# A change to a kernel

A Trainium2 kernel in raw Bass. Each change is traced through the code before it is run; then its result is given, and at the end why.

## The inputs

From the reference program:

~~~python
kernel_name = 'mk_gnn_preln_d1_gnn_r8_358d78'
_drawn_inputs = setup_inputs
def setup_inputs(seed: int=0):
    np.random.seed(seed)
    _w = jnp.asarray
    def _rec_inputs():
        import jax
        import jax.numpy as jnp
        _gk = jax.random.key(seed)
        x = -4.129e-05 + 1 * jax.random.normal(jax.random.fold_in(_gk, 1), (6250, 128), jnp.float32)
        src = jax.random.randint(jax.random.fold_in(_gk, 2), (200000,), 0, 6250, jnp.int32)
        dst = jax.random.randint(jax.random.fold_in(_gk, 3), (200000,), 0, 6250, jnp.int32)
        _o = jnp.argsort(dst, stable=True)
        src = src[_o]
        dst = dst[_o]
        edge_type_16 = jax.random.randint(jax.random.fold_in(_gk, 12), (200000,), 0, 16, jnp.int32)
        return (x, src, dst, edge_type_16)
    x, src, dst, edge_type_16 = _rec_inputs()
    def _L0_gnn_setup():
        import jax, jax.numpy as jnp
        import numpy as np
        N_NODES = 6250
        N_REL = 16
        EMB = 128
        N_BASES = 16
        N_EDGES = 125000
        key = jax.random.key(seed)
        ks = jax.random.split(key, 9)
        src = jax.random.randint(ks[0], (N_EDGES,), 0, N_NODES)
        rel = jax.random.randint(ks[1], (N_EDGES,), 0, N_REL)
        dst = jax.random.randint(ks[2], (N_EDGES,), 0, N_NODES)
        embeddings = jax.random.normal(ks[3], (N_NODES, EMB), dtype=jnp.float32)
        tokeys = jax.random.normal(ks[4], (EMB, EMB), dtype=jnp.float32) / np.sqrt(EMB)
        toqueries = jax.random.normal(ks[5], (EMB, EMB), dtype=jnp.float32) / np.sqrt(EMB)
        relations = jax.random.normal(ks[6], (N_REL, EMB), dtype=jnp.float32)
        comps = jax.random.normal(ks[7], (N_REL, N_BASES), dtype=jnp.float32) / np.sqrt(N_BASES)
        bases_w = jax.random.normal(ks[8], (N_BASES, EMB, EMB), dtype=jnp.float32) / np.sqrt(EMB)
        return {'src': src, 'rel': rel, 'dst': dst, 'embeddings': embeddings, 'tokeys': tokeys, 'toqueries': toqueries, 'relations': relations, 'comps': comps, 'bases_w': bases_w}
    _L0_gnn_all = _L0_gnn_setup()
    _L0_gnn_in = {k: v for k, v in _L0_gnn_all.items() if k in ('tokeys', 'toqueries', 'relations', 'comps', 'bases_w')}
    del _L0_gnn_all
    return {'x': x, 'src': src, 'dst': dst, 'edge_type_16': edge_type_16, 'L0_gnn_tokeys': _L0_gnn_in['tokeys'], 'L0_gnn_toqueries': _L0_gnn_in['toqueries'], 'L0_gnn_relations': _L0_gnn_in['relations'], 'L0_gnn_comps': _L0_gnn_in['comps'], 'L0_gnn_bases_w': _L0_gnn_in['bases_w']}
def setup_inputs(seed=0):
    import zlib
    import numpy as np
    out = dict(_drawn_inputs(seed))
    spreads = {}
    factors = {}
    for name, (base, spread) in spreads.items():
        noise = np.random.default_rng([zlib.crc32(name.encode()), seed]).standard_normal(out[name].shape)
        drawn = base * np.exp(spread * noise) if base else spread * noise
        out[name] = jnp.asarray(drawn.astype(out[name].dtype))
    for name, factor in factors.items():
        out[name] = (out[name] * factor).astype(out[name].dtype)
    return out
~~~

## The kernel

This version passes the check below. Parts that the changes do not touch are left out, as marked.

~~~python
from contextlib import ExitStack
import concourse.bass as bass
from concourse import mybir
from concourse.alu_op_type import AluOpType as ALU
ACT = mybir.ActivationFunctionType
AX = mybir.AxisListType
F32 = mybir.dt.float32
F16 = mybir.dt.float16
BF16 = mybir.dt.bfloat16
I32 = mybir.dt.int32
P = 128
EMB = 128
EPS = 1e-5
def program(nc, x, src, dst, rel, tokeys, toqueries, relations, comps, bases_w, out):
    N = x.shape[0]
    E = src.shape[0]
    R = relations.shape[0]
    NBASE = comps.shape[1]
    assert R == 16 and NBASE == 16 and x.shape[1] == EMB
    NB = -(-N // P)
    LASTN = N - (NB - 1) * P
    EP = 125
    NCOL = E // EP
    TC = 32
    NCH = NCOL // TC
    assert E == EP * NCOL and NCOL == NCH * TC
    WIN = 128
    G = 36
    BCAP = G * P
    STRIDE = 2 * BCAP
    FLOOR = 32
    NREC = NB * STRIDE
    BIG = 2048.0
    SENT = N << 11
    ZROWS = N * R + 1
    Z = nc.dram_tensor("Z_messages", (ZROWS, EMB), F32, kind="Internal").ap()
    stream = nc.dram_tensor("bucket_streams", (NREC // P, P), F32, kind="Internal").ap()
    with ExitStack() as ctx:
        def sb(name, shape, dt):
            return ctx.enter_context(nc.sbuf_tensor(name, shape, dt))
        def sem(name):
            return ctx.enter_context(nc.semaphore(name))
        bank = [ctx.enter_context(nc.psum_tensor(f"bank{i}", [P, 512], F32)) for i in range(8)]
        arena = sb("arena", [P, 3 * G * EMB], F32)
        Q = P // NBASE
        bases = arena[:, 0:EMB * EMB // Q].rearrange("p (h j) -> p h j", j=EMB)
        Gbuf = [arena[:, p * G * EMB:(p + 1) * G * EMB].rearrange("p (k i) -> p k i", k=G) for p in range(2)]
        OW = arena[:, 2 * G * EMB:3 * G * EMB].rearrange("p (k n) -> p k n", k=G)
# ... lines 49 to 51 left out
        ZS = [stage[:, p * 2048:(p + 1) * 2048] for p in range(2)]
        OHS = [stage[0:EP, 4096 + p * 2048:4096 + (p + 1) * 2048].bitcast(F16)
               .rearrange("p (s t) -> p s t", s=WIN) for p in range(2)]
        OHN = [stage[:, p * G * 64:(p + 1) * G * 64].bitcast(BF16).rearrange("p (k n) -> p k n", k=G) for p in range(2)]
        HALF = NB * R // 2
        GCH = -(-NB * EMB // 512)
# ... lines 58 to 68 left out
        X = sb("X", [P, NB, EMB], F32)
# ... lines 70 to 81 left out
        identf = sb("identf", [P, P], F32)
        ident4k = sb("ident4k", [P, P], F32)
        ident16 = sb("ident16", [P, P], F16)
        identb = sb("identb", [P, P], BF16)
        before16 = sb("before16", [EP, EP], F16)
        ones16 = sb("ones16", [EP, 1], F16)
        OHB = [sb(f"OHB{p}", [EP, NB, TC], F16) for p in range(2)]
        SC = [sb(f"SC{p}", [EP, NB, TC], F16) for p in range(2)]
        PFS = sb("PFS", [EP, NB, TC], F16)
        M = sb("M", [EP, NB, TC], F16)
        COUNT = [sb(f"COUNT{p}", [NB, 1], F32) for p in range(2)]
        RK16 = sb("RK16", [EP, TC], F16)
        pay_all = sb("pay_all", [P, 2, TC * 2 * NB], F16)
        PAY = [pay_all[0:EP, p, :].rearrange("p (x b t) -> p x b t", t=TC, x=2) for p in range(2)]
        OHT = pay_all[:, :, :].rearrange("p a b -> p (a b)")[:, 0:G * P].bitcast(BF16)\
            .rearrange("p (k e) -> p k e", k=G)
        DS = [sb(f"DS{p}", [P, 2 * NB], F32) for p in range(2)]
        REC = [sb(f"REC{p}", [NB, WIN], F32) for p in range(2)]
        POS = sb("POS", [NB, NCH + 1], F32)
        LIM = sb("LIM", [NB, 1], F32)
        POSI = sb("POSI", [NB, 1], I32)
        MX = sb("MX", [NB, 1], F32)
        IDXW = [sb(f"IDXW{p}", [NB, 1], I32) for p in range(2)]
        wload = sb("wload", [P, 2, EMB], F32)
        rload = sb("rload", [R, EMB + NBASE], F32)
        KQT = sb("KQT", [P, 2, EMB], F32)
# ... lines 108 to 110 left out
        QI = sb("QI", [P, 2], I32)
# ... lines 112 to 114 left out
        WT = sb("WT", [P, R, EMB], F32)
        H = sb("H", [P, EMB], F32)
        HT = [sb(f"HT{p}", [P, P], F32) for p in range(2)]
        SO = sb("SO", [P, 2 * P], F32)
        PR = [sb(f"PR{p}", [P, P], F32) for p in range(2)]
        V = sb("V", [P, NB, R], F32)
        zrow = sb("zrow", [1, EMB], F32)
        NT = sb("NT", [NB, 6], F32)
        NTI = sb("NTI", [NB, 2], I32)
        ROWI = sb("ROWI", [1, 3 * NB + 1], I32)
        upto16 = sb("upto16", [NB, NB], F32)
        PARI = sb("PARI", [NB, 2], I32)
        RL = [sb(f"RL{p}", [G, P], F32) for p in range(2)]
        RI = sb("RI", [P, G], I32)
        IDX = [sb(f"IDX{p}", [P, G], I32) for p in range(2)]
        NLI = sb("NLI", [P, 2, G], I32)
        NLF = sb("NLF", [P, G], BF16)
        INV = sb("INV", [P, G], F32)
        RRF = sb("RRF", [P, G], BF16)
        OHR = [sb(f"OHR{p}", [P, G, R], BF16) for p in range(2)]
        WC = sb("WC", [P, 6, R], F32)
        W3 = sb("W3", [P, 3, R], BF16)
        M2 = sb("M2", [P, 9, 3, R], F32)
        O = [sb(f"O{p}", [P, EMB], F32) for p in range(2)]
        small = M2[0:EP, 0:4, :, :].rearrange("p k x r -> p (k x r)")
# ... lines 140 to 145 left out
        names = """const x_in w_in bases_in edges_in kq_t kq_sb wt_mm wt_sb comps_d edge edges_done
            stat varr stdd ln ohb scan pf pfread ncount own m_sum ohs idxw mx pos pay d_mm d_sb rec_mm rec_sb scat
            h th ht so_mm so_sb prod z_mm z_sb zst0 zst1 zrow v nt nt_mm nt_row marks_sb marks_st
            rl0 rl1 rl_t ri dec nlf idx inv rrf ohn ohr cnt w w3 tp oht lk m2 we ow gat0 gat1 acc o ost0 ost1
            pool_go pe_go iota_p
            g_edges g_prep g_mask g_cnt_mm g_counted g_idx g_rows g_turn_mm g_turned g_lk g_own g_msg
            g_sum_mm g_added g_out g_stored""".split()
# ... lines 153 to 156 left out
        ost = [s["ost0"], s["ost1"]]
        def over_t(ap, n):
            return ap.unsqueeze(2).broadcast_to([ap.shape[0], ap.shape[1], n])
        def over_b(ap, n):
            return ap.unsqueeze(1).broadcast_to([ap.shape[0], n, ap.shape[1]])
        PIECES = [(48, 49, 2, 128), (0, 16, 1, 0), (16, 32, 7, 0), (32, 48, 0, 0)]
        NCOUNT = bank[2][0:NB, 192:193]
        iotaP = bank[4][:, 0:P]
        WEP = bank[4][:, P:P + G]
        TPB = (6, 7, 5, 0, 1)
        LKB = (0, 1, 5, 6)
        CNT = bank[3][:, 64:64 + R]
        def run_steps(eng, step, last):
            for i in range(4):
                step(i, i % 2)
            with eng.Fori(2, (NB - 1) // 2) as j:
                step(j * 2, 0)
                step(j * 2 + 1, 1)
            for i in range(NB - 1, last + 1):
                step(i, i % 2)
        def dyn(i):
            return not isinstance(i, int)
# ... lines 179 to 194 left out
            def store_z(i, par, n=P):
                sp.wait_ge(s["z_sb"], i * 4 + 4)
                zr = Z[bass.ds(i * (P * R), n * R), :].rearrange("(p r) i -> p (r i)", r=R)
                sp.dma_start(zr, ZS[par][0:n, :]).then_inc(zst[par], 16)
# ... lines 199 to 206 left out
                def bucket(b, par):
                    if dyn(b) or b < NB:
                        if dyn(b) or b >= 2:
                            sp.wait_ge(s["rl_t"], b - 1)
                        sp.dma_start(RL[par][:, :], stream[bass.ds(b * (STRIDE // P), G), :]).then_inc(rl[par], 16)
                    if dyn(b) or b >= 2:
                        store_out(b - 2, par)
                def store_out(b, par, n=P):
                    sp.wait_ge(s["o"], b + 1)
                    sp.dma_start(out[bass.ds(b * P, n), :], O[par][0:n, :]).then_inc(ost[par], 16)
# ... lines 217 to 237 left out
        def _(pool):
# ... lines 239 to 258 left out
            g.iota(POSI[:], [[0, 1]], base=0, channel_multiplier=STRIDE)
            g.drain().then_inc(s["const"], 1)
            pool.wait_ge(s["const"], 2)
            g.tensor_copy(POS[:, 0:1], POSI[:])
            g.memset(restart[:, :, 0:1], 0.0)
# ... lines 264 to 270 left out
            g.affine_select(out=upto16[:], in_=upto16[:], compare_op=ALU.is_ge, fill=0.0, base=0,
                            pattern=[[1, NB]], channel_multiplier=-1)
            g.drain().then_inc(s["const"], 1)
            pool.wait_ge(s["const"], 3)
            g.tensor_scalar_add(LIM[:], POS[:, 0:1], float(BCAP)).then_inc(s["const"], 1)
            def scatter(i, par):
                pool.wait_ge(s["rec_sb"], i + 1)
                pool.wait_ge(s["idxw"], i + 1)
                if dyn(i) or i >= 1:
                    pool.wait_ge(s["scat"], i * 16)
                pool.sem_inc(s["pool_go"], 1)
                g.indirect_dma_start(stream, bass.IndirectOffsetOnAxis(IDXW[par][:, 0:1], 1), REC[par][:], None)\
                    .then_inc(s["scat"], 16)
            def key_query(i, par):
                pool.wait_ge(s["so_sb"], i + 1)
                if dyn(i) or i >= 2:
                    pool.wait_ge(s["rec_mm"], i - 1)
                g.tensor_tensor(PR[par][:], SO[:, 0:P], SO[:, P:2 * P], ALU.mult).then_inc(s["prod"], 1)
            def step(i, par):
                if dyn(i) or 1 <= i <= NB:
                    key_query(i - 1, 1 - par)
                if dyn(i) or 2 <= i:
                    scatter(i - 2, par)
# ... lines 294 to 313 left out
                    def tile(k):
                        g.indirect_dma_start(Gbuf[par][:, k, :], None, Z, bass.IndirectOffsetOnAxis(IDX[par][:, k:k + 1], 0))\
                            .then_inc(gat[par], 16)
                    def tail(k):
                        with pool.If(n > k):
                            tile(k)
                            if k + 1 < G:
                                tail(k + 1)
# ... lines 322 to 340 left out
        def _(dve):
            v = nc.vector
            cnt = {}
            def chain(ins, name):
                cnt[name] = cnt.get(name, 0) + 1
                ins.then_inc(s[name], 1)
                dve.wait_ge(s[name], cnt[name])
            dve.wait_ge(s["edges_in"], 48)
            SRC, DST, REL, A, B = raw
# ... lines 350 to 383 left out
            def bucket_onehot(i, par):
                if dyn(i) or i >= 2:
                    dve.wait_ge(s["m_sum"], i - 1)
                v.tensor_tensor(OHB[par][:], iotaB[:], over_b(q16[:, bass.ds(i * TC, TC)], NB), ALU.is_equal)\
                    .then_inc(s["ohb"], 1)
                dve.wait_ge(s["ohb"], i + 1)
                if dyn(i) or i >= 2:
                    dve.wait_ge(s["pf"], i * 4 - 4)
                v.tensor_tensor_scan(SC[par][:].rearrange("p b t -> p (b t)"),
                                     restart[:].rearrange("p b t -> p (b t)"),
                                     OHB[par][:].rearrange("p b t -> p (b t)"), 0.0, ALU.mult, ALU.add)\
                    .then_inc(s["scan"], 1)
            def payload(i, par):
                if dyn(i) or i >= 2:
                    dve.wait_ge(s["d_mm"], i - 1)
                for k, half in enumerate((hi16, lo16)):
                    v.tensor_tensor(PAY[par][:, k, :, :], OHB[par][:], over_b(half[:, bass.ds(i * TC, TC)], NB), ALU.mult)\
                        .then_inc(s["pay"], 1)
            def chunk_counts(i, par):
                dve.wait_ge(s["ncount"], i + 1)
                if dyn(i) or i >= 1:
                    dve.wait_ge(s["mx"], i)
                    dve.wait_ge(s["pos"], i)
                v.tensor_tensor(MX[:], COUNT[par][:], MX[:], ALU.max).then_inc(s["mx"], 1)
                v.scalar_tensor_tensor(out=POS[:, bass.ds(i + 1, 1)], in0=COUNT[par][:], scalar=POS[:, bass.ds(i, 1)],
                                       in1=LIM[:], op0=ALU.add, op1=ALU.min).then_inc(s["pos"], 1)
# ... lines 410 to 423 left out
            def normalise(i):
                if dyn(i) or i >= 1:
                    dve.wait_ge(s["th"], i)
                v.tensor_scalar(H[:], X[:, bass.ds(i, 1), :].rearrange("p a i -> p (a i)"), mv[:, bass.ds(i, 1), 0],
                                rstd[:, bass.ds(i, 1)], ALU.subtract, ALU.mult).then_inc(s["h"], 1)
            def window_index(i, par):
                if dyn(i) or i >= 2:
                    dve.wait_ge(s["scat"], i * 16 - 16)
                v.tensor_copy(IDXW[par][:], POS[:, bass.ds(i, 1)]).then_inc(s["idxw"], 1)
            def step(i, par):
                if dyn(i) or 2 <= i:
                    window_index(i - 2, par)
                if dyn(i) or i < NB:
                    normalise(i)
                if dyn(i) or i < NCH:
                    chunk_counts(i, par)
                if dyn(i) or i + 1 < NCH:
                    bucket_onehot(i + 1, 1 - par)
                if dyn(i) or i < NCH:
                    payload(i, par)
                if dyn(i) or i < NCH:
                    ranks(i, par)
# ... lines 446 to 450 left out
            v.tensor_copy(IDXW[NCH % 2][:], POS[:, NCH:NCH + 1]).then_inc(s["idxw"], 1)
            dve.wait_ge(s["mx"], NCH)
            chain(v.tensor_tensor(NT[:, 0:1], POS[:, NCH:NCH + 1], POS[:, 0:1], ALU.subtract), "nt")
            chain(v.tensor_scalar(NTI[:, 0:1], NT[:, 0:1], float(P - 1), None, ALU.add), "nt")
# ... lines 455 to 464 left out
            dve.wait_ge(s["nt_row"], 1)
            bad = dve.value_load(ROWI[0:1, 3 * NB:3 * NB + 1], min_val=0, max_val=16 * NB)
            with dve.If(bad < 1):
                def tables(b, par):
                    dve.wait_ge(s["rl_t"], b + 1)
                    if dyn(b) or b >= 1:
                        dve.wait_ge(s["dec"], b * 2)
                        dve.wait_ge(s["idx"], b)
                    v.tensor_copy(RI[:], bank[3][:, 0:G]).then_inc(s["ri"], 1)
                    dve.wait_ge(s["ri"], b + 1)
                    if dyn(b) or b >= 1:
                        dve.wait_ge(s["rrf"], b)
                    v.tensor_scalar(NLI[:, 0, :], RI[:], 127, None, ALU.bitwise_and).then_inc(s["dec"], 1)
                    v.tensor_scalar(NLI[:, 1, :], RI[:], 7, R - 1, ALU.logical_shift_right, ALU.bitwise_and)\
                        .then_inc(s["dec"], 1)
                    v.tensor_scalar(INV[:], RI[:], float(SENT), float(R), ALU.is_ge, ALU.mult).then_inc(s["inv"], 1)
                    dve.wait_ge(s["dec"], b * 2 + 2)
                    dve.wait_ge(s["inv"], b + 1)
                    if dyn(b) or b >= 1:
                        dve.wait_ge(s["ohn"], b)
                        dve.wait_ge(s["ohr"], b)
                    v.tensor_copy(NLF[:], NLI[:, 0, :]).then_inc(s["nlf"], 1)
                    v.tensor_tensor(RRF[:], NLI[:, 1, :], INV[:], ALU.add).then_inc(s["rrf"], 1)
                    dve.wait_ge(s["nlf"], b + 1)
                    dve.wait_ge(s["rrf"], b + 1)
                    if dyn(b) or b >= 2:
                        dve.wait_ge(s["ow"], b - 1)
                    v.tensor_tensor(OHR[par][:], over_b(iotaP[:, 0:R], G), over_t(RRF[:], R), ALU.is_equal)\
                        .then_inc(s["ohr"], 1)
                    v.tensor_tensor(OHN[par], over_b(iotaP, G), over_t(NLF[:], P), ALU.is_equal)\
                        .then_inc(s["ohn"], 1)
                def gather_index(b, par):
                    if dyn(b) or b >= 2:
                        dve.wait_ge(s["acc"], b - 1)
                    v.tensor_scalar(IDX[par][:], RI[:], 7, None, ALU.logical_shift_right).then_inc(s["idx"], 1)
                def weights(b, par):
                    dve.wait_ge(s["cnt"], b + 1)
                    vb = V[:, bass.ds(b, 1), :].rearrange("p a r -> p (a r)")
                    base = 7 * b
                    def link(ins, k):
                        ins.then_inc(s["w"], 1)
                        dve.wait_ge(s["w"], base + k)
                    link(v.tensor_scalar(WC[:, 0, :], CNT, 1.0, None, ALU.max), 1)
                    link(v.tensor_tensor(WC[:, 1, :], WC[:, 0, :], vb, ALU.mult), 2)
                    link(v.reciprocal(WC[:, 2, :], WC[:, 1, :]), 3)
                    link(v.tensor_tensor(WC[:, 3, :], WC[:, 2, :], vb, ALU.mult), 4)
                    if dyn(b) or b >= 1:
                        dve.wait_ge(s["lk"], b)
                    link(v.tensor_copy(W3[:, 0, :], WC[:, 3, :]), 5)
                    link(v.tensor_tensor(WC[:, 4, :], WC[:, 3, :], W3[:, 0, :], ALU.subtract), 6)
                    link(v.tensor_copy(W3[:, 1, :], WC[:, 4, :]), 7)
                    v.tensor_tensor(W3[:, 2, :], WC[:, 4, :], W3[:, 1, :], ALU.subtract).then_inc(s["w3"], 1)
                def edge_weights(b, par):
                    dve.wait_ge(s["lk"], b + 1)
                    for k in range(4):
                        if dyn(b) or b >= 1 or k >= 1:
                            dve.wait_ge(s["we"], b * 4 + k)
                        lk = bank[LKB[k]][:, 0:9 * 3 * R].rearrange("p (k x r) -> p k x r", x=3, r=R)
                        oh = OHR[par][:, 9 * k:9 * k + 9, :].unsqueeze(2).broadcast_to([P, 9, 3, R])
                        v.tensor_tensor(M2[:], lk, oh, ALU.mult).then_inc(s["m2"], 1)
                        dve.wait_ge(s["m2"], b * 4 + k + 1)
                        v.tensor_reduce(WEP[:, 9 * k:9 * k + 9], M2[:].rearrange("p k x r -> p k (x r)"), AX.X, ALU.add)\
                            .then_inc(s["we"], 1)
                def weighted_onehot(b, par):
                    dve.wait_ge(s["we"], b * 4 + 4)
                    if dyn(b) or b >= 1:
                        dve.wait_ge(s["acc"], b)
                    v.tensor_tensor(OW, OHN[par], over_t(WEP, P), ALU.mult).then_inc(s["ow"], 1)
                def finish(b, par):
                    dve.wait_ge(s["acc"], b + 1)
                    if dyn(b) or b >= 2:
                        dve.wait_ge(ost[par], out_total(b))
                    v.scalar_tensor_tensor(out=O[par][:], in0=bank[2][:, 0:EMB], scalar=0.0,
                                           in1=X[:, bass.ds(b, 1), :].rearrange("p a i -> p (a i)"), op0=ALU.max, op1=ALU.add)\
                        .then_inc(s["o"], 1)
                def stepb(b, par, o_total):
                    stored["o"] = o_total
                    if dyn(b) or b + 1 < NB:
                        tables(b + 1, 1 - par)
                    if dyn(b) or b < NB:
                        weights(b, par)
                    if dyn(b) or 1 <= b:
                        finish(b - 1, 1 - par)
                    if dyn(b) or b + 1 < NB:
                        gather_index(b + 1, 1 - par)
                    if dyn(b) or b < NB:
                        edge_weights(b, par)
                        weighted_onehot(b, par)
                stored = {}
                out_total = lambda b: stored["o"]
                for p in range(2):
                    dve.wait_ge(zst[p], 16 * ((NB + 1 - p) // 2))
                v.tensor_copy(iotaP, iotaN[:]).then_inc(s["iota_p"], 1)
                dve.wait_ge(s["iota_p"], 1)
                tables(0, 0)
                gather_index(0, 0)
                for b in range(2):
# ... lines 562 to 579 left out
                def masks(t, base):
                    v.tensor_scalar(gen_node, iotaN[0:EP, :], gen_nloc[:, bass.ds(t, 1)], None, ALU.is_equal)\
                        .then_inc(s["g_mask"], 1)
                    v.tensor_tensor(gen_bucket, iotaB[:, :, 0], q16[:, bass.ds(t, 1)].broadcast_to([EP, NB]), ALU.is_equal)\
                        .then_inc(s["g_mask"], 1)
                    v.tensor_scalar(gen_r, iotaN[0:EP, 0:R], gen_rel[:, bass.ds(t, 1)], None, ALU.is_equal)\
                        .then_inc(s["g_mask"], 1)
                    dve.wait_ge(s["g_mask"], base + 3)
                    v.tensor_tensor(gen_br, over_t(gen_bucket, R), over_b(gen_r, NB), ALU.mult).then_inc(s["g_mask"], 1)
                    dve.wait_ge(s["g_mask"], base + 4)
# ... lines 590 to 625 left out
        def _(act):
# ... lines 627 to 636 left out
            def relu_ht(i, par):
                act.wait_ge(s["th"], i + 1)
                if dyn(i) or i >= 2:
                    act.wait_ge(s["z_mm"], i * 4 - 4)
                a.activation(HT[par][:], bank[6][:, 0:P], ACT.Relu).then_inc(s["ht"], 1)
            def copy_prefix(i, par):
                for k, (b0, b1, pb, c0) in enumerate(PIECES):
                    act.wait_ge(s["pf"], i * 4 + k + 1)
                    if k == 0:
                        if dyn(i) or i >= 2:
                            act.wait_ge(s["mx"], i - 1)
                            act.wait_ge(s["pos"], i - 1)
                        a.copy(COUNT[par][:], NCOUNT).then_inc(s["ncount"], 1)
                        if dyn(i) or i >= 1:
                            act.wait_ge(s["own"], i)
                    a.copy(PFS[:, b0:b1, :].rearrange("p b t -> p (b t)"), bank[pb][0:EP, c0:c0 + (b1 - b0) * TC])\
                        .then_inc(s["pfread"], 1)
            def copy_so(i):
                act.wait_ge(s["so_mm"], i + 1)
                if dyn(i) or i >= 1:
                    act.wait_ge(s["prod"], i)
                a.copy(SO[:], bank[6][:, 0:2 * P]).then_inc(s["so_sb"], 1)
            def copy_d(i, par):
                act.wait_ge(s["d_mm"], i + 1)
                if dyn(i) or i >= 2:
                    act.wait_ge(s["rec_mm"], i - 1)
                a.copy(DS[par][:], bank[2][:, 0:2 * NB]).then_inc(s["d_sb"], 1)
            def copy_rec(i, par):
                act.wait_ge(s["rec_mm"], i + 1)
                if dyn(i) or i >= 2:
                    act.wait_ge(s["scat"], i * 16 - 16)
                a.activation(REC[par][:], bank[3][0:NB, 0:WIN], ACT.Copy, bias=BIG * 4097).then_inc(s["rec_sb"], 1)
                if dyn(i) or i < NB:
                    a.activation(V[:, bass.ds(i, 1), :].rearrange("p a r -> p (a r)"), bank[3][:, 256:256 + R],
                                 ACT.Exp, scale=1.0 / EMB).then_inc(s["v"], 1)
                else:
                    a.copy(stats[0:1, 0, 0:1], stats[0:1, 0, 1:2]).then_inc(s["v"], 1)
            def copy_z(i, par):
                for k in range(4):
                    act.wait_ge(s["z_mm"], i * 4 + k + 1)
                    if k == 0 and (dyn(i) or i >= 2):
                        act.wait_ge(zst[par], z_total(i))
                    a.copy(ZS[par][:, k * 512:(k + 1) * 512], bank[4 + k % 2][:, :]).then_inc(s["z_sb"], 1)
            tot = {}
            z_total = lambda i: tot["z"]
            def step(i, par, zt):
                tot["z"] = zt
                if dyn(i) or i < NCH:
                    copy_prefix(i, par)
                if dyn(i) or i < NB:
                    relu_ht(i, par)
                if dyn(i) or 1 <= i <= NCH:
                    copy_d(i - 1, 1 - par)
                if dyn(i) or i < NB:
                    copy_so(i)
                    copy_z(i, par)
                if dyn(i) or 2 <= i:
                    copy_rec(i - 2, par)
# ... lines 695 to 699 left out
            for i in range(NB - 1, NCH + 2):
                step(i, i % 2, (i // 2) * 16)
            act.wait_ge(s["nt_row"], 1)
            bad = act.value_load(ROWI[0:1, 3 * NB:3 * NB + 1], min_val=0, max_val=16 * NB)
            with act.If(bad < 1):
                def bucket(b, par):
                    act.wait_ge(s["tp"], b + 1)
                    if dyn(b) or b >= 1:
                        act.wait_ge(s["lk"], b)
                    for k in range(5):
                        n = min(8, G - 8 * k)
                        a.copy(OHT[:, 8 * k:8 * k + n, :].rearrange("p k e -> p (k e)"),
                               bank[TPB[k]][:, :].bitcast(BF16)[:, 0:n * P]).then_inc(s["oht"], 1)
                bucket(0, 0)
                bucket(1, 1)
                with act.Fori(1, (NB - 1) // 2) as j:
                    bucket(j * 2, 0)
                    bucket(j * 2 + 1, 1)
                bucket(NB - 1, 0)
            with act.If(bad > 0):
                with act.Fori(0, NCOL) as t:
                    act.wait_ge(s["g_turn_mm"], t + 1)
                    a.copy(gen_nodeT, bank[6][:, 0:EP]).then_inc(s["g_turned"], 1)
        @block.tensor
        def _(pe):
# ... lines 725 to 727 left out
            t_.transpose(bank[4][:, 0:P], wload[:, 0, :], identf[:])
            t_.transpose(bank[4][:, P:2 * P], wload[:, 1, :], identf[:]).then_inc(s["kq_t"], 1)
            t_.transpose(bank[5][:, 0:R], rload[:, 0:EMB], identf[0:R, 0:R])
            t_.transpose(bank[5][0:NBASE, 64:64 + R], rload[:, EMB:EMB + NBASE], identf[0:R, 0:R])\
# ... lines 732 to 757 left out
            def transpose_h(i):
                pe.wait_ge(s["h"], i + 1)
                if dyn(i) or i >= 1:
                    pe.wait_ge(s["so_sb"], i)
                t_.transpose(bank[6][:, 0:P], H[:], identf[:]).then_inc(s["th"], 1)
# ... lines 763 to 775 left out
            def keys_queries(i, par):
                pe.wait_ge(s["ht"], i + 1)
                t_.matmul(bank[6][:, 0:P], KQT[:, 0, :], HT[par][:], start=True, stop=True)
                t_.matmul(bank[6][:, P:2 * P], KQT[:, 1, :], HT[par][:], start=True, stop=True)\
                    .then_inc(s["so_mm"], 1)
            def messages(i, par):
                for k in range(4):
                    if dyn(i) or i >= 1 or k >= 2:
                        pe.wait_ge(s["z_sb"], i * 4 + k - 1)
                    t_.matmul(bank[4 + k % 2][:, :], HT[par][:], WT[:, 4 * k:4 * k + 4, :].rearrange("p r i -> p (r i)"),
                              start=True, stop=True).then_inc(s["z_mm"], 1)
            def records(i, par):
                pe.wait_ge(s["d_sb"], i + 1)
                if dyn(i) or i >= 1:
                    pe.wait_ge(s["rec_sb"], i)
                    pe.wait_ge(s["v"], i)
                if dyn(i) or i < NB:
                    pe.wait_ge(s["prod"], i + 1)
                    t_.matmul(bank[3][:, 256:256 + R], PR[par][:], relT[:], start=True, stop=True)
                t_.matmul(bank[3][0:NB, 0:WIN], DS[par][:, 0:NB], ident4k[:], start=True, stop=False)
                t_.matmul(bank[3][0:NB, 0:WIN], DS[par][:, NB:2 * NB], identf[:], start=False, stop=True)\
                    .then_inc(s["rec_mm"], 1)
            def step(i, par):
                if dyn(i) or i < NCH:
                    prefix(i, par)
                if dyn(i) or i < NB:
                    transpose_h(i)
                if dyn(i) or 1 <= i <= NCH:
                    compact(i - 1, 1 - par)
                if dyn(i) or i < NB:
                    keys_queries(i, par)
                    messages(i, par)
                if dyn(i) or 2 <= i:
                    records(i - 2, par)
            run_steps(pe, step, NCH + 1)
            pe.wait_ge(s["rec_sb"], NCH)
            pe.wait_ge(s["v"], NCH)
            pe.wait_ge(s["nt"], 10)
            t_.matmul(bank[3][0:1, 0:NB], NT[:, 1:2], identf[0:NB, 0:NB], start=True, stop=True)
# ... lines 815 to 820 left out
            with pe.If(bad < 1):
                def turn_records(b, par, rl_total):
                    pe.wait_ge(rl[par], rl_total)
                    if dyn(b) or b >= 1:
                        pe.wait_ge(s["ri"], b)
                    if dyn(b) or b >= 2:
                        pe.wait_ge(s["w"], b * 7 - 7)
                    pe.sem_inc(s["pe_go"], 1)
                    t_.transpose(bank[3][:, 0:G], RL[par][:], identf[0:G, 0:G]).then_inc(s["rl_t"], 1)
                def tables(b, par):
                    pe.wait_ge(s["ohn"], b + 1)
                    pe.wait_ge(s["ohr"], b + 1)
                    if dyn(b) or b + 1 < NB:
                        pe.wait_ge(s["ri"], b + 2)
                    for k in range(G):
                        mm = t_.matmul(CNT, OHN[par][:, k, :], OHR[par][:, k, :], start=(k == 0), stop=(k == G - 1))
                    mm.then_inc(s["cnt"], 1)
                    if dyn(b) or b >= 1:
                        pe.wait_ge(s["m2"], b * 4)
                        pe.wait_ge(s["oht"], b * 5)
                    for k in range(G):
                        mm = t_.transpose(bank[TPB[k // 8]][:, :].bitcast(BF16)[:, k % 8 * P:(k % 8 + 1) * P],
                                          OHN[par][:, k, :], identb[:])
                    mm.then_inc(s["tp"], 1)
                def lookups(b):
                    pe.wait_ge(s["oht"], b * 5 + 5)
                    pe.wait_ge(s["w3"], b + 1)
                    for k in range(G):
                        m = k % 9
                        mm = t_.matmul(bank[LKB[k // 9]][:, m * 3 * R:(m + 1) * 3 * R], OHT[:, k, :],
                                       W3[:].rearrange("p x r -> p (x r)"), start=(m == 0), stop=True,
                                       skip_group_check=True)
                    mm.then_inc(s["lk"], 1)
                def aggregate(b, par):
                    g_total = pe.value_load(ROWI[0:1, bass.ds(b + (1 + par) * NB, 1)], min_val=16 * FLOOR, max_val=16 * G * (NB + 1) // 2)
                    pe.wait_ge(s["ow"], b + 1)
                    pe.wait_ge(gat[par], g_total)
                    if dyn(b) or b >= 1:
                        pe.wait_ge(s["o"], b)
                    for k in range(G):
                        mm = t_.matmul(bank[2][:, 0:EMB], OW[:, k, :], Gbuf[par][:, k, :],
                                       start=(k == 0), stop=(k == G - 1))
                    mm.then_inc(s["acc"], 1)
                def stepb(b, par, rl_total):
                    if dyn(b) or b + 1 < NB:
                        turn_records(b + 1, 1 - par, rl_total)
                    if dyn(b) or b < NB:
                        tables(b, par)
                    if dyn(b) or b >= 1:
                        aggregate(b - 1, 1 - par)
                    if dyn(b) or b < NB:
                        lookups(b)
# ... lines 873 to 903 left out
_INS = ["x", "src", "dst", "edge_type_16", "L0_gnn_tokeys", "L0_gnn_toqueries", "L0_gnn_relations",
        "L0_gnn_comps", "L0_gnn_bases_w"]
def kernel(**inputs):
# ... lines 907 to 912 left out
    for name in _INS:
        a = _np.ascontiguousarray(inputs[name])
        arrays[f"in_{name}"] = a
        args.append(nc.dram_tensor(f"in_{name}", a.shape, _mybir.dt.from_np(a.dtype), kind="ExternalInput").ap())
    o = nc.dram_tensor("out_0", inputs["x"].shape, _mybir.dt.float32, kind="ExternalOutput").ap()
# ... lines 918 to 921 left out
~~~

## The check

Each version is built for the chip and then run in the instruction-level simulator with its race detector on. The run must end, and the outputs must be finite and agree with the reference within bounds. A version can fail by a data race, a semaphore race, a deadlock, NaN or inf, wrong values, a read of memory that it has not written, or a refusal by the build. The simulator fills memory that was never written with NaN and refuses most reads of bytes that still belong to an earlier tile.

## Change 1, to the kernel above

~~~diff
--- before.py
+++ after.py
@@ -93,8 +93,10 @@
         RK16 = sb("RK16", [EP, TC], F16)
         pay_all = sb("pay_all", [P, 2, TC * 2 * NB], F16)
         PAY = [pay_all[0:EP, p, :].rearrange("p (x b t) -> p x b t", t=TC, x=2) for p in range(2)]
-        OHT = pay_all[:, :, :].rearrange("p a b -> p (a b)")[:, 0:G * P].bitcast(BF16)\
-            .rearrange("p (k e) -> p k e", k=G)
+        late = pay_all[:, :, :].rearrange("p a b -> p (a b)")
+        ORT = late[:, 0:G // 2 * P].bitcast(BF16).rearrange("p (k e) -> p k e", e=P)
+        BD = late[:, G // 2 * P:G // 2 * P + 2 * P].bitcast(BF16).rearrange("p (t n) -> p t n", t=2)
+        own8 = late[:, G // 2 * P + 2 * P:G // 2 * P + 2 * P + 16 * P].bitcast(F32).rearrange("p (t n) -> p t n", t=8)
         DS = [sb(f"DS{p}", [P, 2 * NB], F32) for p in range(2)]
         REC = [sb(f"REC{p}", [NB, WIN], F32) for p in range(2)]
         POS = sb("POS", [NB, NCH + 1], F32)
@@ -132,8 +134,14 @@
         INV = sb("INV", [P, G], F32)
         RRF = sb("RRF", [P, G], BF16)
         OHR = [sb(f"OHR{p}", [P, G, R], BF16) for p in range(2)]
-        WC = sb("WC", [P, 6, R], F32)
-        W3 = sb("W3", [P, 3, R], BF16)
+        WC = sb("WC", [P, 6, P], F32)
+        W3 = sb("W3", [P, 2, P], BF16)
+        CX = sb("CX", [P, P], F32)
+        VR = sb("VR", [P, 8, R], F32)
+        ORD = sb("ORD", [P, G, 4, R], BF16)
+        RS = sb("RS", [P, 8, R], F32)
+        T8 = sb("T8", [P, 8], F32)
+        X3 = sb("X3", [P, 3], F32)
         M2 = sb("M2", [P, 9, 3, R], F32)
         O = [sb(f"O{p}", [P, EMB], F32) for p in range(2)]
         small = M2[0:EP, 0:4, :, :].rearrange("p k x r -> p (k x r)")
@@ -146,7 +154,7 @@
         names = """const x_in w_in bases_in edges_in kq_t kq_sb wt_mm wt_sb comps_d edge edges_done
             stat varr stdd ln ohb scan pf pfread ncount own m_sum ohs idxw mx pos pay d_mm d_sb rec_mm rec_sb scat
             h th ht so_mm so_sb prod z_mm z_sb zst0 zst1 zrow v nt nt_mm nt_row marks_sb marks_st
-            rl0 rl1 rl_t ri dec nlf idx inv rrf ohn ohr cnt w w3 tp oht lk m2 we ow gat0 gat1 acc o ost0 ost1
+            rl0 rl1 rl_t ri dec nlf idx inv rrf ohn ohr ord vr cnt cm cx cs masks x3 w w3 bd tp oht lk ow gat0 gat1 acc o ost0 ost1
             pool_go pe_go iota_p
             g_edges g_prep g_mask g_cnt_mm g_counted g_idx g_rows g_turn_mm g_turned g_lk g_own g_msg
             g_sum_mm g_added g_out g_stored""".split()
@@ -162,10 +170,10 @@
         PIECES = [(48, 49, 2, 128), (0, 16, 1, 0), (16, 32, 7, 0), (32, 48, 0, 0)]
         NCOUNT = bank[2][0:NB, 192:193]
         iotaP = bank[4][:, 0:P]
-        WEP = bank[4][:, P:P + G]
-        TPB = (6, 7, 5, 0, 1)
-        LKB = (0, 1, 5, 6)
-        CNT = bank[3][:, 64:64 + R]
+        CNT = bank[3][:, 64:64 + P]
+        VT = bank[3][:, 64 + P:64 + 2 * P]
+        TPB = (5, 6, 7)
+        LKB = ((0, 1), (6, 7))
         def run_steps(eng, step, last):
             for i in range(4):
                 step(i, i % 2)
@@ -465,12 +473,13 @@
             dve.wait_ge(s["nt_row"], 1)
             bad = dve.value_load(ROWI[0:1, 3 * NB:3 * NB + 1], min_val=0, max_val=16 * NB)
             with dve.If(bad < 1):
-                def tables(b, par):
+                def records(b):
                     dve.wait_ge(s["rl_t"], b + 1)
                     if dyn(b) or b >= 1:
                         dve.wait_ge(s["dec"], b * 2)
                         dve.wait_ge(s["idx"], b)
                     v.tensor_copy(RI[:], bank[3][:, 0:G]).then_inc(s["ri"], 1)
+                def tables(b, par):
                     dve.wait_ge(s["ri"], b + 1)
                     if dyn(b) or b >= 1:
                         dve.wait_ge(s["rrf"], b)
@@ -488,7 +497,8 @@
                     dve.wait_ge(s["nlf"], b + 1)
                     dve.wait_ge(s["rrf"], b + 1)
                     if dyn(b) or b >= 2:
-                        dve.wait_ge(s["ow"], b - 1)
+                        dve.wait_ge(s["ow"], b * 9 - 9)
+                        dve.wait_ge(s["ord"], b - 1)
                     v.tensor_tensor(OHR[par][:], over_b(iotaP[:, 0:R], G), over_t(RRF[:], R), ALU.is_equal)\
                         .then_inc(s["ohr"], 1)
                     v.tensor_tensor(OHN[par], over_b(iotaP, G), over_t(NLF[:], P), ALU.is_equal)\
@@ -497,39 +507,51 @@
                     if dyn(b) or b >= 2:
                         dve.wait_ge(s["acc"], b - 1)
                     v.tensor_scalar(IDX[par][:], RI[:], 7, None, ALU.logical_shift_right).then_inc(s["idx"], 1)
+                def own_counts(b):
+                    dve.wait_ge(s["cnt"], b + 1)
+                    if dyn(b) or b >= 1:
+                        dve.wait_ge(s["cx"], b)
+                    for h in range(2):
+                        v.tensor_tensor(own8[:, 4 * h:4 * h + 4, :], bank[h][:, :].rearrange("p (t n) -> p t n", t=4),
+                                        over_t(T8[:, 4 * h:4 * h + 4], P), ALU.mult).then_inc(s["cm"], 1)
+                    dve.wait_ge(s["cm"], b * 2 + 2)
+                    if dyn(b) or b >= 1:
+                        dve.wait_ge(s["cs"], b)
+                    v.tensor_copy(VR[:], V[:, bass.ds(b, 1), :].broadcast_to([P, 8, R])).then_inc(s["vr"], 1)
+                    v.tensor_reduce(CX[:], own8.rearrange("p t n -> p n t"), AX.X, ALU.add).then_inc(s["cx"], 1)
                 def weights(b, par):
-                    dve.wait_ge(s["cnt"], b + 1)
-                    vb = V[:, bass.ds(b, 1), :].rearrange("p a r -> p (a r)")
-                    base = 7 * b
+                    dve.wait_ge(s["cs"], b + 1)
+                    base = 10 * b
                     def link(ins, k):
                         ins.then_inc(s["w"], 1)
                         dve.wait_ge(s["w"], base + k)
                     link(v.tensor_scalar(WC[:, 0, :], CNT, 1.0, None, ALU.max), 1)
-                    link(v.tensor_tensor(WC[:, 1, :], WC[:, 0, :], vb, ALU.mult), 2)
+                    link(v.tensor_tensor(WC[:, 1, :], VT, WC[:, 0, :], ALU.mult), 2)
                     link(v.reciprocal(WC[:, 2, :], WC[:, 1, :]), 3)
-                    link(v.tensor_tensor(WC[:, 3, :], WC[:, 2, :], vb, ALU.mult), 4)
-                    if dyn(b) or b >= 1:
-                        dve.wait_ge(s["lk"], b)
+                    link(v.tensor_tensor(WC[:, 3, :], VT, WC[:, 2, :], ALU.mult), 4)
                     link(v.tensor_copy(W3[:, 0, :], WC[:, 3, :]), 5)
                     link(v.tensor_tensor(WC[:, 4, :], WC[:, 3, :], W3[:, 0, :], ALU.subtract), 6)
                     link(v.tensor_copy(W3[:, 1, :], WC[:, 4, :]), 7)
-                    v.tensor_tensor(W3[:, 2, :], WC[:, 4, :], W3[:, 1, :], ALU.subtract).then_inc(s["w3"], 1)
-                def edge_weights(b, par):
-                    dve.wait_ge(s["lk"], b + 1)
-                    for k in range(4):
-                        if dyn(b) or b >= 1 or k >= 1:
-                            dve.wait_ge(s["we"], b * 4 + k)
-                        lk = bank[LKB[k]][:, 0:9 * 3 * R].rearrange("p (k x r) -> p k x r", x=3, r=R)
-                        oh = OHR[par][:, 9 * k:9 * k + 9, :].unsqueeze(2).broadcast_to([P, 9, 3, R])
-                        v.tensor_tensor(M2[:], lk, oh, ALU.mult).then_inc(s["m2"], 1)
-                        dve.wait_ge(s["m2"], b * 4 + k + 1)
-                        v.tensor_reduce(WEP[:, 9 * k:9 * k + 9], M2[:].rearrange("p k x r -> p k (x r)"), AX.X, ALU.add)\
-                            .then_inc(s["we"], 1)
+                    link(v.tensor_tensor(WC[:, 5, :], WC[:, 4, :], W3[:, 1, :], ALU.subtract), 8)
+                    link(v.tensor_scalar(WC[:, 0, :], WC[:, 5, :], X3[:, 2:3], None, ALU.mult), 9)
+                    link(v.scalar_tensor_tensor(out=WC[:, 1, :], in0=W3[:, 1, :], scalar=X3[:, 1:2], in1=WC[:, 0, :],
+                                                op0=ALU.mult, op1=ALU.add), 10)
+                    if dyn(b) or b >= 1:
+                        dve.wait_ge(s["lk"], b * 5)
+                    for h in range(2):
+                        half = slice(64 * h, 64 * h + 64)
+                        v.scalar_tensor_tensor(out=BD[half, h, :], in0=W3[half, 0, :], scalar=X3[half, 0:1],
+                                               in1=WC[half, 1, :], op0=ALU.mult, op1=ALU.add).then_inc(s["bd"], 1)
                 def weighted_onehot(b, par):
-                    dve.wait_ge(s["we"], b * 4 + 4)
                     if dyn(b) or b >= 1:
                         dve.wait_ge(s["acc"], b)
-                    v.tensor_tensor(OW, OHN[par], over_t(WEP, P), ALU.mult).then_inc(s["ow"], 1)
+                    for k in range(5):
+                        dve.wait_ge(s["lk"], b * 5 + k + 1)
+                        for h in range(2 if k < 4 else 1):
+                            n = 8 * k + 4 * h
+                            v.tensor_tensor(OW[:, n:n + 4, :], OHN[par][:, n:n + 4, :],
+                                            bank[LKB[k % 2][h]][:, :].rearrange("p (t n) -> p t n", t=4), ALU.mult)\
+                                .then_inc(s["ow"], 1)
                 def finish(b, par):
                     dve.wait_ge(s["acc"], b + 1)
                     if dyn(b) or b >= 2:
@@ -540,22 +562,32 @@
                 def stepb(b, par, o_total):
                     stored["o"] = o_total
                     if dyn(b) or b + 1 < NB:
+                        records(b + 1)
+                    if dyn(b) or b < NB:
+                        own_counts(b)
+                        weights(b, par)
+                    if dyn(b) or b + 1 < NB:
                         tables(b + 1, 1 - par)
-                    if dyn(b) or b < NB:
-                        weights(b, par)
                     if dyn(b) or 1 <= b:
                         finish(b - 1, 1 - par)
                     if dyn(b) or b + 1 < NB:
                         gather_index(b + 1, 1 - par)
                     if dyn(b) or b < NB:
-                        edge_weights(b, par)
                         weighted_onehot(b, par)
                 stored = {}
                 out_total = lambda b: stored["o"]
                 for p in range(2):
                     dve.wait_ge(zst[p], 16 * ((NB + 1 - p) // 2))
                 v.tensor_copy(iotaP, iotaN[:]).then_inc(s["iota_p"], 1)
-                dve.wait_ge(s["iota_p"], 1)
+                v.memset(BD[:], 0.0).then_inc(s["iota_p"], 1)
+                identt = identf[:].rearrange("p (t r) -> p t r", r=R)
+                v.tensor_reduce(CX[:, 0:R], identt.rearrange("p t r -> p r t"), AX.X, ALU.add).then_inc(s["masks"], 1)
+                v.tensor_reduce(T8[:], identt, AX.X, ALU.add).then_inc(s["masks"], 1)
+                dve.wait_ge(s["masks"], 2)
+                v.tensor_copy(RS[:], over_b(CX[:, 0:R], 8)).then_inc(s["iota_p"], 1)
+                v.tensor_tensor(X3[:], T8[:, 0:3], T8[:, 4:7], ALU.add).then_inc(s["iota_p"], 1)
+                dve.wait_ge(s["iota_p"], 4)
+                records(0)
                 tables(0, 0)
                 gather_index(0, 0)
                 for b in range(2):
@@ -702,14 +734,22 @@
             act.wait_ge(s["nt_row"], 1)
             bad = act.value_load(ROWI[0:1, 3 * NB:3 * NB + 1], min_val=0, max_val=16 * NB)
             with act.If(bad < 1):
+                def spread_relations(b, par):
+                    act.wait_ge(s["ohr"], b + 1)
+                    if dyn(b) or b >= 1:
+                        act.wait_ge(s["tp"], b)
+                    a.copy(ORD[:], OHR[par][:].unsqueeze(2).broadcast_to([P, G, 4, R])).then_inc(s["ord"], 1)
                 def bucket(b, par):
                     act.wait_ge(s["tp"], b + 1)
                     if dyn(b) or b >= 1:
-                        act.wait_ge(s["lk"], b)
-                    for k in range(5):
-                        n = min(8, G - 8 * k)
-                        a.copy(OHT[:, 8 * k:8 * k + n, :].rearrange("p k e -> p (k e)"),
+                        act.wait_ge(s["lk"], b * 5)
+                    for k in range(3):
+                        n = min(8, G // 2 - 8 * k)
+                        a.copy(ORT[:, 8 * k:8 * k + n, :].rearrange("p k e -> p (k e)"),
                                bank[TPB[k]][:, :].bitcast(BF16)[:, 0:n * P]).then_inc(s["oht"], 1)
+                    if dyn(b) or b + 1 < NB:
+                        spread_relations(b + 1, 1 - par)
+                spread_relations(0, 0)
                 bucket(0, 0)
                 bucket(1, 1)
                 with act.Fori(1, (NB - 1) // 2) as j:
@@ -824,36 +864,50 @@
                     if dyn(b) or b >= 1:
                         pe.wait_ge(s["ri"], b)
                     if dyn(b) or b >= 2:
-                        pe.wait_ge(s["w"], b * 7 - 7)
+                        pe.wait_ge(s["w"], b * 10 - 10)
                     pe.sem_inc(s["pe_go"], 1)
                     t_.transpose(bank[3][:, 0:G], RL[par][:], identf[0:G, 0:G]).then_inc(s["rl_t"], 1)
                 def tables(b, par):
                     pe.wait_ge(s["ohn"], b + 1)
                     pe.wait_ge(s["ohr"], b + 1)
+                    if dyn(b) or b >= 1:
+                        pe.wait_ge(s["ow"], b * 9)
+                    for k in range(9):
+                        n = min(8, G - k // 2 * 8)
+                        mm = t_.matmul(bank[k % 2][0:n * R, :],
+                                       OHR[par][:, k // 2 * 8:k // 2 * 8 + n, :].rearrange("p k r -> p (k r)"),
+                                       OHN[par][:, 4 * k:4 * k + 4, :].rearrange("p k n -> p (k n)"),
+                                       start=(k < 2), stop=True, skip_group_check=True)
+                    mm.then_inc(s["cnt"], 1)
+                    if dyn(b) or b >= 1:
+                        pe.wait_ge(s["oht"], b * 3)
+                    pe.wait_ge(s["ord"], b + 1)
+                    for k in range(G // 2):
+                        mm = t_.transpose(bank[TPB[k // 8]][:, :].bitcast(BF16)[:, k % 8 * P:(k % 8 + 1) * P],
+                                          ORD[:, 2 * k:2 * k + 2, :, :].rearrange("p k x r -> p (k x r)"), identb[:])
+                    mm.then_inc(s["tp"], 1)
+                def sum_counts(b):
+                    pe.wait_ge(s["v"], NCH)
+                    pe.wait_ge(s["cx"], b + 1)
                     if dyn(b) or b + 1 < NB:
                         pe.wait_ge(s["ri"], b + 2)
-                    for k in range(G):
-                        mm = t_.matmul(CNT, OHN[par][:, k, :], OHR[par][:, k, :], start=(k == 0), stop=(k == G - 1))
-                    mm.then_inc(s["cnt"], 1)
-                    if dyn(b) or b >= 1:
-                        pe.wait_ge(s["m2"], b * 4)
-                        pe.wait_ge(s["oht"], b * 5)
-                    for k in range(G):
-                        mm = t_.transpose(bank[TPB[k // 8]][:, :].bitcast(BF16)[:, k % 8 * P:(k % 8 + 1) * P],
-                                          OHN[par][:, k, :], identb[:])
-                    mm.then_inc(s["tp"], 1)
+                    pe.wait_ge(s["vr"], b + 1)
+                    t_.matmul(VT, VR[:].rearrange("p t r -> p (t r)"), identf[:], start=True, stop=True)
+                    t_.matmul(CNT, RS[:].rearrange("p t r -> p (t r)"), CX[:], start=True, stop=True).then_inc(s["cs"], 1)
                 def lookups(b):
-                    pe.wait_ge(s["oht"], b * 5 + 5)
-                    pe.wait_ge(s["w3"], b + 1)
-                    for k in range(G):
-                        m = k % 9
-                        mm = t_.matmul(bank[LKB[k // 9]][:, m * 3 * R:(m + 1) * 3 * R], OHT[:, k, :],
-                                       W3[:].rearrange("p x r -> p (x r)"), start=(m == 0), stop=True,
-                                       skip_group_check=True)
-                    mm.then_inc(s["lk"], 1)
+                    pe.wait_ge(s["oht"], b * 3 + 3)
+                    pe.wait_ge(s["bd"], b * 2 + 2)
+                    for k in range(5):
+                        if k >= 2:
+                            pe.wait_ge(s["ow"], b * 9 + 2 * k - 2)
+                        for m in range(4 if k < 4 else 2):
+                            mm = t_.matmul(bank[LKB[k % 2][m // 2]][:, m % 2 * 2 * P:(m % 2 + 1) * 2 * P], ORT[:, 4 * k + m, :],
+                                           BD[:].rearrange("p t n -> p (t n)"), start=(m % 2 == 0), stop=True,
+                                           skip_group_check=True)
+                        mm.then_inc(s["lk"], 1)
                 def aggregate(b, par):
                     g_total = pe.value_load(ROWI[0:1, bass.ds(b + (1 + par) * NB, 1)], min_val=16 * FLOOR, max_val=16 * G * (NB + 1) // 2)
-                    pe.wait_ge(s["ow"], b + 1)
+                    pe.wait_ge(s["ow"], b * 9 + 9)
                     pe.wait_ge(gat[par], g_total)
                     if dyn(b) or b >= 1:
                         pe.wait_ge(s["o"], b)
@@ -866,6 +920,7 @@
                         turn_records(b + 1, 1 - par, rl_total)
                     if dyn(b) or b < NB:
                         tables(b, par)
+                        sum_counts(b)
                     if dyn(b) or b >= 1:
                         aggregate(b - 1, 1 - par)
                     if dyn(b) or b < NB:
~~~

### Trace

1. The diff, in its order.
 - `OHT` gives way to `ORT`, `BD` and `own8`, all inside `pay_all`.
 - `WC` and `W3` widen; `CX`, `VR`, `ORD`, `RS`, `T8`, `X3` are new.
 - Semaphores `m2` and `we` go; `ord vr cm cx cs masks x3 bd` come.
 - `CNT` becomes bank 3 columns 64:192 and `VT` 192:320; `TPB` is (5,6,7); `LKB` is ((0,1),(6,7)).
 - DVE: `records` is split from `tables`; `own_counts` is new; `weights` has 10 links plus two `bd`; `weighted_onehot` makes 9 `ow` per bucket; setup builds the masks.
 - ACT: `spread_relations` is new, and `bucket` makes three copies.
 - PE: counts take nine wide matmuls, then 18 transposes, `sum_counts`, and five `lk` groups.

2. Space and views. `pay_all` holds 2*32*2*49 = 6272 fp16 elements. `ORT` takes 0:2304 (18*128), `BD` 2304:2560, `own8` 2560:4608, which is 1024 fp32 = 8*128 starting at byte 5120. All fit, disjoint and aligned. New tensors add about 9.1 KiB. The visible buffers come to roughly 180 KB before hidden ones, so the total cannot be formed; nothing printed shows an overflow.

3. Is `pay_all` free when DVE runs `v.memset(BD[:], 0.0)`? PE read `PAY` in `compact` (left out), which precedes its wait on `rec_sb` NCH and the NT matmul. DVE has passed `nt_row` 1, downstream of that, and matmuls complete in order. `own8` and `ORT` are written later, after `cnt` and `tp`. Free.

4. Mask algebra. The first reduce gives `CX[p,r]` = 1 where p%16 == r; `T8[p,t]` = 1 where p//16 == t. `masks` 2 is awaited before `RS` and `X3`, and `iota_p` 4 before use; the four increments are iotaP, BD, RS, X3. `X3[p,j]` is 1 for p//16 equal to j or j+4. All of `CX`, `T8`, `RS`, `X3` and `BD` is written before first use (`CX` 0:16 for `RS`, all of it before `sum_counts`).

5. Counts. k=0 writes bank 0 with rows (tiles 0-7, r) and columns (tiles 0-3, n); k=1 writes bank 1 for columns of tiles 4-7. `T8[:, 4h:4h+4]` keeps the diagonal. k=2,4,6 accumulate in bank 0; k=8 has n=4, 64 rows, tiles 32-35, columns 32-35, also diagonal. Does `start=(k < 2)` suffice? The Trainium skill's PSUM page says a start matmul clears the written quadrants' bits over the bank and overwrites; both starts span 128 rows and 512 columns, so later ones add. Reducing `own8` over t gives `CX[(t,r),n]`, and `RS.T @ CX` sums the eight groups into every (t,r) row. `VT[(t,r),n]` is `V[n,r]`. Values agree with the old counts.

6. Weights and lookup. `BD` rows in each half are j=0 high, j=1 middle, j=2 low, j=3 zero; block (half, h) is nonzero only for its own h. A transposed pair of `ORD` tiles has rows (tile,x,r), 128 in all. The product gives the three-part weight of the edge's relation at every node; `OHN` selects the node. Invalid records have relation index at least 16, hence an all-zero `OHR`. k=4, m=0,1 use ORT 16,17 and fill bank 0, read as tiles 32:36. m odd has start false on cleared columns and overwrites. Correct.

7. Banks 0 and 1. `tables(b)` waits `ow` 9b, so all reads for b-1 are done; at b=1 that is 9, at b=48 it is 432. `lookups` waits `bd` 2b+2, behind `cx`, so `own_counts` has read. k=2 waits 9b+2, k=3 9b+4, k=4 9b+6: exactly the pairs that free those banks. No overlap of PE and DVE.

8. Banks 5-7. The transposes follow `ow` 9b and `oht` 3b, covering both DVE and ACT readers. Group k=1 writes 6 and 7 after `oht` 3b+3. ACT's read starts after `tp` b+1. Closed.

9. Bank 3. Could `turn_records(b+1)` collide with the weights of b-1? Its wait is `w` 10(b+1)-10 = 10b, after link 4's last read. At b+1=1 no such read exists. `sum_counts(b)` waits `ri` b+2. For b=48 neither wait runs, but `cx` 49 comes from `own_counts(48)`, behind all links of `weights(47)`, and `records(48)` was finished earlier. First-phase rec and V readers are covered by `rec_sb` and `v` NCH. Closed.

10. Buffer reuse. `own8` is rewritten after `cx` b, `CX` and `VR` after `cs` b, `BD` after `lk` 5b. `W3` and `WC` row 1 are last read by the `bd` pair. Is that read finished before `weights(b+1)` writes? `weighted_onehot(b)` waits `lk`, and PE raised it only after `bd` 2b+2: ordered. `tables(b+1)` on DVE waits `ow` 9b and `ord` b, and PE's read of that parity is covered by `cnt`. `ORD` is rewritten after `tp` of the previous bucket; `ORT` after `lk` 5b. `RI` keeps its `dec` and `idx` waits, and `inv` is awaited in `tables`. No hole.

11. Deadlock? DVE in trip b: `records(b+1)` needs `rl_t` b+2, from PE's `turn_records(b+1)`, needing `ri` b+1 and `w` 10b, both past. `own_counts(b)` needs `cnt`, which needs `ohn` b+1 from the previous trip. `weights(b)` needs `cs`; PE first needs `oht` 3b and `ord` b+1. ACT issues that ord after `ohr` b+1 and `tp` b, both past. `finish(b-1)` needs `aggregate(b-1)`, which PE issues behind `sum_counts(b)` and ahead of `lookups(b)`. `lookups(b)` needs `oht` 3b+3, copied before ACT waits on `ohr` b+2, and DVE's `tables(b+1)` needs only `ord` b. At b=0 `spread_relations(0, 0)` runs first; at b=48 the next spread is skipped. No cycle. The gather code is partly left out; its visible index order is unchanged.

12. Operand legality. Each new DVE tensor op has at most one PSUM tensor input. The SBUF pairs in the half operations start at partition 0 or at 64 together. PSUM writes are fp32 matmuls or aligned bf16 transposes. The ACT broadcast copy has three free dimensions. Printed code no longer uses `m2`, `we`, `WEP` or `OHT`; `M2` survives for `small`.

13. Weighing. No fault appears. The riskiest new access is the reuse of banks 0/1 by counts and lookups in one trip, closed by `pe.wait_ge(s["bd"], b * 2 + 2)` and `pe.wait_ge(s["ow"], b * 9)`. What remains is hidden space use and unseen lines. The forecast is a pass.

Verdict before the run: it passes the check (chance of passing: 84 in 100).

### Result

The version passed the check. It also gave the right result on a Trainium2 chip.

## Why change 1 passed

A near version failed with a data race:

~~~text
RaceCondition: Single-core race (core 0)
READ(RS) without proper synchronization with prior op WRITE(RS) which is Pool instruction #37, but this READ is only synchronized with Pool instructions through #36.
Prior Instruction I-237 :  PL TensorScalarAffineSelect out=[dt.float32@RS_set:[[128, 128], [1, 128]]] in=[R[Pool_val_1065353216_238], dt.float32@RS_set:[[128, 128], [1, 128]]] base=0 pattern=[[0, 8], [-1, 16]] channel_multiplier=1 compare_op=AluOpType.not_equal fill_value=nan 
[cut]
~~~

From that version to this one:

~~~diff
--- before.py
+++ after.py
@@ -282,16 +282,4 @@
             pool.wait_ge(s["const"], 3)
             g.tensor_scalar_add(LIM[:], POS[:, 0:1], float(BCAP)).then_inc(s["const"], 1)
-            g.memset(RS[:], 0.0)
-            g.memset(T8[:], 1.0)
-            g.drain().then_inc(s["masks"], 1)
-            pool.wait_ge(s["masks"], 1)
-            for k in range(8):
-                g.affine_select(out=RS[:], in_=RS[:], compare_op=ALU.not_equal, fill=1.0, base=-R * k,
-                                pattern=[[0, 8], [-1, R]], channel_multiplier=1)
-            g.affine_select(out=T8[:], in_=T8[:], compare_op=ALU.is_ge, fill=0.0, base=0,
-                            pattern=[[-R, 8]], channel_multiplier=1)
-            g.affine_select(out=T8[:], in_=T8[:], compare_op=ALU.is_ge, fill=0.0, base=R - 1,
-                            pattern=[[R, 8]], channel_multiplier=-1)
-            g.drain().then_inc(s["masks"], 1)
             def scatter(i, par):
                 pool.wait_ge(s["rec_sb"], i + 1)
@@ -593,7 +581,11 @@
                 v.tensor_copy(iotaP, iotaN[:]).then_inc(s["iota_p"], 1)
                 v.memset(BD[:], 0.0).then_inc(s["iota_p"], 1)
+                identt = identf[:].rearrange("p (t r) -> p t r", r=R)
+                v.tensor_reduce(CX[:, 0:R], identt.rearrange("p t r -> p r t"), AX.X, ALU.add).then_inc(s["masks"], 1)
+                v.tensor_reduce(T8[:], identt, AX.X, ALU.add).then_inc(s["masks"], 1)
                 dve.wait_ge(s["masks"], 2)
+                v.tensor_copy(RS[:], over_b(CX[:, 0:R], 8)).then_inc(s["iota_p"], 1)
                 v.tensor_tensor(X3[:], T8[:, 0:3], T8[:, 4:7], ALU.add).then_inc(s["iota_p"], 1)
-                dve.wait_ge(s["iota_p"], 3)
+                dve.wait_ge(s["iota_p"], 4)
                 records(0)
                 tables(0, 0)
~~~

The easiest place to break was the construction of the new constants `RS`, `T8` and `X3`. DVE reduces `identf` into `CX[:, 0:R]` and `T8`. `dve.wait_ge(s["masks"], 2)` covers both writes before `RS` copies `CX` and `X3` adds slices of `T8`. `dve.wait_ge(s["iota_p"], 4)` then covers all four setup writes. PE reads `RS` only after `pe.wait_ge(s["cx"], b + 1)`, an increment that DVE makes after that wait.

The near version built `RS` on Pool with eight in-place `affine_select` calls and no wait between them. The message gives the write as I-237 with `base=0`, which is the k=0 call. Its reader is cut off. It is likely the k=1 call, whose `in_=RS[:]` is ordered only by `pool.wait_ge(s["masks"], 1)`, which fits "only synchronized with Pool instructions through #36". The deciding rule, from the message, is that a read needs synchronisation with the prior write even on one queue. The skill's GPSIMD page says consecutive Pool instructions are no barrier between cores. Both calls start at partition 0 over 128 partitions, so each core would meet only its own rows. Harm on a chip from this pair is not run. The new version removes the chain and waits between its dependent DVE steps.

The trace in hindsight. Step 4 decided the place where the near version failed: it checked that "`masks` 2 is awaited before `RS` and `X3`" and counted four `iota_p` increments. Recounted: 6272 elements in `pay_all`, `own8` at 2560:4608, about 9.1 KiB of growth, `ow` at 9 and 432, group waits 9b+2, 9b+4 and 9b+6, and `turn_records(b+1)` at `w` 10b. Step 4 left the PE read of `RS` implicit; `cx` orders it. Step 13 ranked banks 0 and 1 as riskiest; that risk is real and closed, though the near run failed in the mask setup. Step 3 rested on the left-out `compact`, step 11 on left-out gather code, and step 2 could form no total. The passing build and run settle those doubts.

To carry over. When a change builds constant masks by several dependent instructions on one engine, check each in-place or chained read for a wait or an explicit drain after the write it uses, then follow the constant to its first reader on another engine.
